# A change to a kernel

A Trainium2 kernel in Tile for eight cores. Each change is traced through the code before it is run; then its result is given, and at the end why.

## The inputs

From the reference program:

~~~python
kernel_name = 'mk_conv_preact_d2_conv_nchw512_r2_324dd7'
~~~

The reference program's inputs, by name, type and shape, before any split over the cores:

~~~text
x: bfloat16 [4, 256, 32, 32]
L0_conv_h_qkv_w: bfloat16 [256, 384]
L0_conv_h_proj_w: bfloat16 [128, 128]
L0_conv_h_proj_b: bfloat16 [128]
L0_conv_l_q_w: bfloat16 [256, 128]
L0_conv_l_kv_w: bfloat16 [256, 256]
L0_conv_l_proj_w: bfloat16 [128, 128]
L0_conv_l_proj_b: bfloat16 [128]
L1_conv_weight: bfloat16 [256, 256, 3, 3]
L1_conv_bias: bfloat16 [256]
L1_conv_mask_weight: bfloat16 [256]
L1_conv_filter: bfloat16 [256, 1]
~~~

## The kernel

This version passes the check below. Lines that stand in the diff are not repeated here, as marked.

~~~python
import numpy as np
import ml_dtypes
from concourse import mybir, bass
from concourse.libnrt import logical_to_physical_core_id, PhysicalAddress
from concourse.kernels.custom_comms.operand import get_peer_info
F32 = mybir.dt.float32
BF = mybir.dt.bfloat16
ALU = mybir.AluOpType
ACT = mybir.ActivationFunctionType
AX = mybir.AxisListType
SCALE = 32 ** (-0.5)
MAGIC = 12582912.0
PXY, IX, FL, NT = 0, 50, 66, 68
def input_shard_spec():
    return {
        "x": (("core_a", "core_b"), None, None, None),
        "L1_conv_weight": (("core_a", "core_b", "hbm"), None, None, None),
    }
def _core_table():
    t = np.zeros((2, NT), np.float32)
    for h in range(2):
# ... lines 22 to 28 stand in the diff
def _const_bf():
    hsel = np.zeros((128, 4), np.float32)
    for p in range(128):
        hsel[p, p // 32] = 1.0
    return np.concatenate([np.eye(128, dtype=np.float32), hsel], 1).astype(ml_dtypes.bfloat16)
def _const_f32():
    g = np.zeros((128, 128), np.float32)
    for p in range(128):
        g[p, (p // 8) * 8:(p // 8) * 8 + 8] = 1.0 / 8192
    return g
def _peer(arm, r):
    base = int(arm.logical) - int(arm.logical) % 8
    return get_peer_info(arm.pa, PhysicalAddress.from_phys(logical_to_physical_core_id(base + r)))
def _to(p):
    return dict(pid=p.peer_pid, routing_id=p.peer_routing_id, dma_engine_mask=p.peer_dma_mask)
def kernel(tc, ins, outs):
# ... lines 45 to 50 stand in the diff
    with tc.sbuf_pool(name="sb", bufs=1) as sb, \
            tc.psum_pool(name="pbig", bufs=2) as pbig, \
            tc.psum_pool(name="pmm", bufs=2) as pmm, \
            tc.psum_pool(name="pcv", bufs=2) as pcv:
        def mm():
            return pmm.tile([128, 512], F32, name="mm")
        def cv():
# ... lines 58 to 102 stand in the diff
            nc.vector.memset(kz[:], 0.0)
# ... lines 104 to 124 stand in the diff
            me = sb.tile([128, 2, 2], F32, name="me")
            p2 = [sb.tile([128, 16, 16], F32, name=f"p2_{ct}") for ct in range(2)]
            for ct in range(2):
                p1 = sb.tile([128, 16, 32], F32, name=f"p1_{ct}")
                v = xf[ct][:].rearrange("p (a t c) -> p a t c", t=2, c=32)
                nc.vector.tensor_tensor(out=p1[:], in0=v[:, :, 0], in1=v[:, :, 1], op=ALU.add)
                w = p1[:].rearrange("p a (b t) -> p a b t", t=2)
                nc.vector.scalar_tensor_tensor(out=p2[ct][:], in0=w[:, :, :, 0], scalar=1.0, in1=w[:, :, :, 1],
# ... lines 133 to 138 stand in the diff
            nc.vector.tensor_copy(out=gm[:], in_=gps[:, 0:4].rearrange("p (a b) -> p a b", b=2))
            rs = sb.tile([128, 2], F32, name="rs")
            nb = sb.tile([128, 2], F32, name="nb")
            nc.vector.tensor_tensor(out=rs[:], in0=gm[:, :, 0], in1=gm[:, :, 0], op=ALU.mult)
            nc.vector.tensor_tensor(out=rs[:], in0=rs[:], in1=gm[:, :, 1], op=ALU.subtract)
            rstd(rs[:], rs[:])
# ... lines 145 to 150 stand in the diff
                return ap.rearrange("p (a r c) -> p r a c", r=2, c=32)
            for ct in range(2):
                nc.vector.tensor_scalar(out=pn[ct][:], in0=p2[ct][:].rearrange("p a b -> p (a b)"), scalar1=rs4[:, ct:ct + 1],
                                        scalar2=nb[:, ct:ct + 1], op0=ALU.mult, op1=ALU.add)
            nc.scalar.activation(out=xn[1][:].rearrange("p (r a c) -> p r a c", r=2, c=32), in_=par(xo[1][:]),
                                 func=ACT.Identity, scale=rs[:, 1:2], bias=nb[:, 1:2])
            nc.vector.tensor_scalar(out=xn[0][:].rearrange("p (r a c) -> p r a c", r=2, c=32), in0=par(xo[0][:]),
                                    scalar1=rs[:, 0:1], scalar2=nb[:, 0:1], op0=ALU.mult, op1=ALU.add)
            xnv = [xn[ct][:].rearrange("p (r w c) -> p r c w", r=2, c=2) for ct in range(2)]
            kps = mm()
            for ct in range(2):
                nc.tensor.matmul(kps[:, 0:256], lhsT=wkv[:, ct, 0:128], rhs=pn[ct][:], start=ct == 0, stop=ct == 1)
# ... lines 163 to 174 stand in the diff
                    for b in range(2):
                        for i in range(2):
                            h, blk = pr * 2 + i, b2 * 2 + b
                            nc.tensor.matmul(sps[:, i * 512 + b * 256:i * 512 + (b + 1) * 256],
# ... lines 179 to 186 stand in the diff
                for blk in range(4):
                    nc.tensor.matmul(nt[c:c + 64, blk * 128:(blk + 1) * 128], lhsT=nmxw[:, blk, c:c + 64], rhs=ident,
                                     start=True, stop=True)
                nc.scalar.copy(out=qa[pr][c:c + 64], in_=nt[c:c + 64])
            pt = sb.tile([128, 2, 4, 512], BF, name="pt")
            def probs(pr):
                for kb in range(2):
                    tps = pbig.tile([128, 1024], F32, name="big")
                    for i in range(2):
                        nc.tensor.matmul(tps[:, i * 512:(i + 1) * 512], lhsT=kz[:, pr * 2 + i, kb * 128:(kb + 1) * 128],
# ... lines 197 to 254 stand in the diff
            hs = sb.tile([128, 4, 4], F32, name="hs")
            scv = scp[:, 0:64].rearrange("p (n m h) -> p n m h", n=4, m=4)
# ... lines 257 to 333 stand in the diff
                nc.vector.scalar_tensor_tensor(out=nv[:], in0=g[:, 0:1], scalar=g[:, 0:1], in1=g[:, 1:2], op0=ALU.mult, op1=ALU.subtract)
                r = sb.tile([128, 1], F32, name=f"r{ct}")
                n_ = sb.tile([128, 1], F32, name=f"n{ct}")
# ... lines 337 to 346 stand in the diff
                nc.vector.tensor_scalar(out=mu[:], in0=z[:, 2:4], scalar1=r[:], scalar2=z[:, 0:1], op0=ALU.mult, op1=ALU.mult)
                nc.vector.tensor_scalar(out=mu[:], in0=mu[:], scalar1=1.0, scalar2=32.0, op0=ALU.max, op1=ALU.min)
                nc.vector.tensor_scalar(out=mu[:], in0=mu[:], scalar1=MAGIC, scalar2=MAGIC, op0=ALU.add, op1=ALU.subtract)
                nc.vector.tensor_scalar(out=ab[ct][:, 0:18], in0=tab[:, 0:18], scalar1=mu[:, 0:1], scalar2=None, op0=ALU.subtract)
                nc.vector.tensor_scalar(out=ab[ct][:, 18:50], in0=tab[:, 18:50], scalar1=mu[:, 1:2], scalar2=None, op0=ALU.subtract)
                nc.vector.scalar_tensor_tensor(out=ab[ct][:], in0=ab[ct][:], scalar=-1.0, in1=ab[ct][:], op0=ALU.mult, op1=ALU.max)
                nc.vector.tensor_scalar(out=ab[ct][:], in0=ab[ct][:], scalar1=nmw[:, ct:ct + 1], scalar2=0.5, op0=ALU.mult, op1=ALU.add)
            mk = [sb.tile([128, 18, 32], F32, name=f"mk{ct}") for ct in range(2)]
            pm = [sb.tile([128, 18, 32], BF, name=f"pm{ct}") for ct in range(2)]
            def apply(ct, lo_, hi):
                n = hi - lo_
                nc.vector.tensor_tensor(out=mk[ct][:, lo_:hi], in0=ab[ct][:, lo_:hi].unsqueeze(2).to_broadcast([128, n, 32]),
                                        in1=ab[ct][:, 18:50].unsqueeze(1).to_broadcast([128, n, 32]), op=ALU.add)
                nc.vector.scalar_tensor_tensor(out=pm[ct][:, lo_:hi].rearrange("p q c -> p (q c)"),
                                               in0=mk[ct][:, lo_:hi].rearrange("p q c -> p (q c)"), scalar=-1.0,
                                               in1=gx[ct][:, lo_ * 32:hi * 32], op0=ALU.max, op1=ALU.mult)
                if lo_ == 0:
                    nc.vector.scalar_tensor_tensor(out=xr[ct][:, 0:18:17, 1:33], in0=pm[ct][:, 0:2], scalar=0.0,
# ... lines 365 to 383 stand in the diff
                for t in range(9):
                    nc.tensor.matmul(cvp[o][:, ph * 512:ph * 512 + 256].rearrange("p (r c) -> p r c", c=32),
# ... lines 386 to 418 stand in the diff
~~~

## The check

Each version is built for the chip and then run in the instruction-level simulator with its race detector on. The run must end, and the outputs must be finite and agree with the reference within bounds. A version can fail by a data race, a semaphore race, a deadlock, NaN or inf, wrong values, a read of memory that it has not written, or a refusal by the build. The simulator fills memory that was never written with NaN and refuses most reads of bytes that still belong to an earlier tile. Tile gives a tile its slot at its first write; tiles of one tag take their slots in the order in which the code first writes them, while other ready work may be reordered; a deadlock over slots is found when the kernel is built.

## Change 1, to the kernel above

~~~diff
--- before.py
+++ after.py
@@ -22,7 +22,7 @@
         own = h * 16 + np.arange(16) + 1
         t[h, 0:18] = np.concatenate([[own[0] - 1, own[-1] + 1], own])
         t[h, 18:50] = np.arange(32) + 1
-        t[h, IX:IX + 16] = own
+        t[h, IX:IX + 16] = np.concatenate([own[0::2], own[1::2]])
         t[h, FL] = float(h == 1)
         t[h, FL + 1] = float(h == 0)
     return t
@@ -45,6 +45,8 @@
     nc = tc.nc
     x, out = ins["x"], outs[0]
     POOL = [mybir.EngineType.Pool]
+    STORE = POOL + [mybir.EngineType.SP, mybir.EngineType.Activation]
+    ORDERED = {mybir.EngineType.Pool, mybir.EngineType.PE, mybir.EngineType.Activation, mybir.EngineType.DVE, mybir.EngineType.SP}
     bfc = nc.inline_tensor(_const_bf())
     f32c = nc.inline_tensor(_const_f32())
     ctab = nc.inline_tensor(_core_table())
@@ -58,45 +60,47 @@
             return pcv.tile([128, 512], F32, name="cv")
         wt_mine = sb.tile([128, 576], BF, name="wt_mine")
         wt = sb.tile([128, 8, 576], BF, name="wt")
-        msg = [sb.tile([128, 70], F32, name=f"msg{i}") for i in range(2)]
-        xe = [sb.tile([128, 582], F32, name=f"xe{i}") for i in range(2)]
+        msg = [sb.tile([128, 68], F32, name=f"msg{i}") for i in range(2)]
+        xe = [sb.tile([128, 580], F32, name=f"xe{i}") for i in range(2)]
         recv = [sb.tile([128, 2, 8, 256], BF, name=f"recv{i}") for i in range(2)]
         with tc.collective(replica_groups=[list(range(8))],
-                           shared_outs=[wt[:]] + [t[:, 0:70] for t in xe] + [t[:] for t in recv], sems=11) as cc:
+                           shared_outs=[wt[:]] + [t[:, 0:68] for t in xe] + [t[:] for t in recv], sems=11) as cc, \
+                tc.manual_schedule(engines=ORDERED):
             xf = [sb.tile([128, 1024], BF, name=f"xf{i}") for i in range(2)]
             for ct, q in ((0, nc.sync), (1, nc.scalar)):
                 q.dma_start(out=xf[ct][:], in_=x[0, ct * 128:(ct + 1) * 128].rearrange("c h w -> c (h w)"))
+            nc.scalar.preload_act_table_set("natural_log_exp_and_others")
+            gmat = sb.tile([128, 128], F32, name="gmat")
+            nc.sync.dma_start(out=gmat[:], in_=f32c[:])
             half = nc.sync.partition_id() % 2
             cbf = sb.tile([128, 132], BF, name="cbf")
-            nc.scalar.dma_start(out=cbf[:], in_=bfc[:])
+            nc.gpsimd.dma_start(out=cbf[:], in_=bfc[:])
             ident, hsel = cbf[:, 0:128], cbf[:, 128:132]
-            gmat = sb.tile([128, 128], F32, name="gmat")
-            nc.scalar.dma_start(out=gmat[:], in_=f32c[:])
-            nc.scalar.preload_act_table_set("natural_log_exp_and_others")
             wkv = sb.tile([128, 2, 256], BF, name="wkv")
-            nc.sync.dma_start(out=wkv[:], in_=ins["L0_conv_l_kv_w"].rearrange("(t p) c -> p t c", p=128))
+            nc.scalar.dma_start(out=wkv[:], in_=ins["L0_conv_l_kv_w"].rearrange("(t p) c -> p t c", p=128))
             xo = [sb.tile([128, 512], BF, name=f"xo{i}") for i in range(2)]
             for ct in range(2):
                 nc.sync.dma_start(out=xo[ct][:].rearrange("p (r c) -> p r c", c=32),
                                   in_=x[0, ct * 128:(ct + 1) * 128, bass.ds(half * 16, 16), :])
             wlq = sb.tile([128, 2, 128], BF, name="wlq")
-            nc.sync.dma_start(out=wlq[:], in_=ins["L0_conv_l_q_w"].rearrange("(t p) c -> p t c", p=128))
+            nc.scalar.dma_start(out=wlq[:], in_=ins["L0_conv_l_q_w"].rearrange("(t p) c -> p t c", p=128))
+            whq = sb.tile([128, 2, 384], BF, name="whq")
+            nc.sync.dma_start(out=whq[:], in_=ins["L0_conv_h_qkv_w"].rearrange("(t p) c -> p t c", p=128))
             cw = sb.tile([32, 2304], BF, name="cw")
             nc.gpsimd.dma_start(out=cw[:], in_=ins["L1_conv_weight"].rearrange("o i a b -> o (i a b)"))
-            whq = sb.tile([128, 2, 384], BF, name="whq")
-            nc.sync.dma_start(out=whq[:], in_=ins["L0_conv_h_qkv_w"].rearrange("(t p) c -> p t c", p=128))
             tab = sb.tile([128, NT], F32, name="tab")
             nc.sync.dma_start(out=tab[:], in_=ctab[bass.ds(half, 1), :].to_broadcast([128, NT]))
             wlp = sb.tile([128, 128], BF, name="wlp")
             nc.sync.dma_start(out=wlp[:], in_=ins["L0_conv_l_proj_w"][:, :])
-            small = sb.tile([128, 8], BF, name="small")
-            for k, nm in ((4, "L1_conv_mask_weight"), (2, "L1_conv_bias")):
+            whp = sb.tile([128, 128], BF, name="whp")
+            nc.sync.dma_start(out=whp[:], in_=ins["L0_conv_h_proj_w"].rearrange("(h d) c -> d h c", h=4))
+            brow = sb.tile([1, 2, 128], BF, name="brow")
+            nc.sync.dma_start(out=brow[:, 0, :], in_=ins["L0_conv_h_proj_b"].rearrange("(o p) -> o p", o=1))
+            nc.sync.dma_start(out=brow[:, 1, :], in_=ins["L0_conv_l_proj_b"].rearrange("(o p) -> o p", o=1))
+            small = sb.tile([128, 6], BF, name="small")
+            for k, nm in ((2, "L1_conv_mask_weight"), (0, "L1_conv_bias")):
                 nc.gpsimd.dma_start(out=small[:, k:k + 2], in_=ins[nm].rearrange("(t p) -> p t", p=128))
-            nc.gpsimd.dma_start(out=small[:, 6:8], in_=ins["L1_conv_filter"].rearrange("(t p) o -> p (t o)", p=128))
-            nc.gpsimd.dma_start(out=small[:, 0:1], in_=ins["L0_conv_h_proj_b"].rearrange("(p o) -> p o", o=1))
-            nc.gpsimd.dma_start(out=small[:, 1:2], in_=ins["L0_conv_l_proj_b"].rearrange("(p o) -> p o", o=1))
-            whp = sb.tile([128, 128], BF, name="whp")
-            nc.gpsimd.dma_start(out=whp[:], in_=ins["L0_conv_h_proj_w"].rearrange("(h d) c -> d h c", h=4))
+            nc.gpsimd.dma_start(out=small[:, 4:6], in_=ins["L1_conv_filter"].rearrange("(t p) o -> p (t o)", p=128))
             warm = sb.tile([128, 512], BF, name="warm")
             nc.vector.memset(warm[:], 0.0)
             kz = sb.tile([128, 4, 256], BF, name="kz")
@@ -104,21 +108,16 @@
             for h in range(4):
                 p = (h * 32 + 64) % 128
                 nc.vector.memset(kz[p:p + 1, h, :], 1.0)
-            vz = sb.tile([128, 2, 640], BF, name="vz")
-            nc.vector.memset(vz[:], 0.0)
-            for o in (64, 256):
-                nc.vector.memset(vz[:, :, o:o + 320].rearrange("p k (h c) -> p k h c", c=160)[:, :, :, 0:32], 1.0)
-            nmxw = sb.tile([128, 4, 128], BF, name="nmxw")
-            nc.vector.memset(nmxw[:], 0.0)
             xr = [sb.tile([128, 18, 34], BF, name=f"xr{i}") for i in range(2)]
             for ct in range(2):
                 nc.vector.memset(xr[ct][:, :, 0:34:33], 0.0)
-                nc.vector.memset(msg[ct][:, 3:4], 0.0)
             eps = sb.tile([128, 1], F32, name="eps")
             nc.vector.memset(eps[:], 1e-5)
             wm = pbig.tile([128, 1024], F32, name="big")
-            for k in range(10):
-                nc.tensor.matmul(wm[:, 0:512], lhsT=warm[:, 0:128], rhs=warm[:], start=True, stop=True)
+            def heat(n):
+                for k in range(n):
+                    nc.tensor.matmul(wm[:, 0:512], lhsT=warm[:, 0:128], rhs=warm[:], start=True, stop=True)
+            heat(10)
             def rstd(dst, nv):
                 nc.scalar.activation(out=dst, in_=nv, func=ACT.Ln, bias=eps[:], scale=-1.0)
                 nc.scalar.activation(out=dst, in_=dst, func=ACT.Exp, scale=-0.5)
@@ -133,6 +132,10 @@
                                                op0=ALU.mult, op1=ALU.add, accum_out=me[:, ct, 0:1])
                 sq = sb.tile([128, 1024], BF, name="sq")
                 nc.scalar.activation(out=sq[:], in_=xf[ct][:], func=ACT.Square, accum_out=me[:, ct, 1:2])
+            nmxw = sb.tile([128, 4, 128], BF, name="nmxw")
+            nc.vector.memset(nmxw[:], 0.0)
+            onesw = sb.tile([128, 512], BF, name="onesw")
+            nc.vector.memset(onesw[:], 1.0)
             gps = mm()
             nc.tensor.matmul(gps[:, 0:4], lhsT=gmat[:], rhs=me[:].rearrange("p a b -> p (a b)"), start=True, stop=True)
             gm = sb.tile([128, 2, 2], F32, name="gm")
@@ -145,6 +148,13 @@
             rs4 = sb.tile([128, 2], F32, name="rs4")
             nc.vector.scalar_tensor_tensor(out=nb[:], in0=gm[:, :, 0], scalar=-1.0, in1=rs[:], op0=ALU.mult, op1=ALU.mult)
             nc.vector.tensor_scalar(out=rs4[:], in0=rs[:], scalar1=0.25, scalar2=None, op0=ALU.mult)
+            wps = cv()
+            wpb = wps[:].bitcast(BF)
+            cwv = cw[:].rearrange("o (i t) -> o i t", t=9)
+            for ct in range(2):
+                for t in range(9):
+                    nc.tensor.transpose(wpb[:, (ct * 9 + t) * 32:(ct * 9 + t + 1) * 32],
+                                        cwv[:, ct * 128:(ct + 1) * 128, t], cbf[0:32, 0:32])
             pn = [sb.tile([128, 256], BF, name=f"pn{i}") for i in range(2)]
             xn = [sb.tile([128, 512], BF, name=f"xn{i}") for i in range(2)]
             def par(ap):
@@ -163,12 +173,21 @@
             qps = mm()
             for ct in range(2):
                 nc.tensor.matmul(qps[:], lhsT=wlq[:, ct], rhs=xn[ct][:], start=ct == 0, stop=ct == 1)
-            for h in range(4):
-                e_ = nc.vector.tensor_copy if h < 2 else nc.scalar.copy
-                e_(out=kz[h * 32:(h + 1) * 32, h, :], in_=kps[h * 32:(h + 1) * 32, 0:256])
+            nc.scalar.copy(out=wt_mine[:], in_=wpb[:, 0:576])
+            def kcopy(eng, h):
+                eng(out=kz[h * 32:(h + 1) * 32, h, :], in_=kps[h * 32:(h + 1) * 32, 0:256])
             qa = [sb.tile([128, 512], BF, name=f"qa{i}") for i in range(2)]
-            nc.vector.tensor_copy(out=qa[0][0:64], in_=qps[0:64])
-            nc.scalar.copy(out=qa[1][64:128], in_=qps[64:128])
+            kcopy(nc.vector.tensor_copy, 1)
+            kcopy(nc.scalar.copy, 0)
+            nc.vector.tensor_copy(out=qa[1][64:128], in_=qps[64:128])
+            nc.scalar.copy(out=qa[0][0:64], in_=qps[0:64])
+            qs = sb.tile([128, 512], BF, name="qs")
+            ks = sb.tile([128, 512], BF, name="ks")
+            def hproj(j, dst):
+                ps = cv()
+                for ct in range(2):
+                    nc.tensor.matmul(ps[:], lhsT=whq[:, ct, j * 128:(j + 1) * 128], rhs=xnv[ct], start=ct == 0, stop=ct == 1)
+                nc.scalar.copy(out=dst[:], in_=ps[:])
             def maxima(pr):
                 for b2 in range(2):
                     sps = pbig.tile([128, 1024], F32, name="big")
@@ -179,8 +198,10 @@
                                              lhsT=qa[pr][h * 32:(h + 1) * 32, blk * 128:(blk + 1) * 128],
                                              rhs=kz[h * 32:(h + 1) * 32, h, :], start=True, stop=True)
                     c = (pr * 64 + 64) % 128
+                    yield
                     nc.vector.tensor_reduce(out=nmxw[:, b2 * 2:b2 * 2 + 2, c:c + 64:32].rearrange("p b i -> p i b"),
                                             in_=sps[:].rearrange("p (i b k) -> p i b k", i=2, b=2), axis=AX.X, op=ALU.max, negate=True)
+                    yield
             def maxima_t(pr):
                 c = (pr * 64 + 64) % 128
                 nt = mm()
@@ -197,58 +218,39 @@
                                          rhs=qa[pr][:], start=True, stop=True)
                     nc.scalar.activation(out=pt[:, kb, pr * 2:pr * 2 + 2, :].rearrange("p h c -> p (h c)"), in_=tps[:],
                                          func=ACT.Exp, scale=SCALE)
-            rl = sb.tile([128, 512], F32, name="rl")
-            los = sb.tile([128, 512], BF, name="los")
-            def mix(pr):
-                lo = mm()
-                for i in range(2):
-                    for kb in range(2):
-                        h = pr * 2 + i
-                        nc.tensor.matmul(lo[:], lhsT=vz[:, kb, h * 128:(h + 1) * 128], rhs=pt[:, kb, h],
-                                         start=i == 0 and kb == 0, stop=i == 1 and kb == 1)
-                v, d = pr * 64, (pr * 64 + 64) % 128
-                nc.scalar.activation(out=rl[d:d + 64], in_=lo[d:d + 64], func=ACT.Ln)
-                return lo
-            def mix2(pr, lo):
-                v, d = pr * 64, (pr * 64 + 64) % 128
-                rx = sb.tile([128, 512], F32, name=f"rx{pr}")
-                nc.scalar.activation(out=rx[v:v + 64], in_=rl[d:d + 64], func=ACT.Exp, scale=-1.0)
-                nc.vector.tensor_tensor(out=los[v:v + 64], in0=lo[v:v + 64], in1=rx[v:v + 64], op=ALU.mult)
-            maxima(0)
-            qs = sb.tile([128, 512], BF, name="qs")
-            ks = sb.tile([128, 512], BF, name="ks")
-            for j, dst in ((0, qs), (1, ks)):
-                ps = cv()
-                for ct in range(2):
-                    nc.tensor.matmul(ps[:], lhsT=whq[:, ct, j * 128:(j + 1) * 128], rhs=xnv[ct], start=ct == 0, stop=ct == 1)
-                nc.scalar.copy(out=dst[:], in_=ps[:])
-            maxima_t(0)
+            m0, m1 = maxima(0), maxima(1)
+            next(m0)
+            hproj(0, qs)
+            hproj(1, ks)
+            next(m0)
+            next(m0)
+            kcopy(nc.scalar.copy, 2)
+            kcopy(nc.scalar.copy, 3)
             prod = sb.tile([128, 4, 4, 128], BF, name="prod")
             nc.vector.tensor_tensor(out=prod[:], in0=qs[:].rearrange("p (n w) -> p n w", n=4).unsqueeze(2).to_broadcast([128, 4, 4, 128]),
                                     in1=ks[:].rearrange("p (m w) -> p m w", m=4).unsqueeze(1).to_broadcast([128, 4, 4, 128]), op=ALU.mult)
-            maxima(1)
-            probs(0)
+            next(m0)
+            next(m1)
+            scp = cv()
+            for n in range(4):
+                for m in range(4):
+                    nc.tensor.matmul(scp[:, (n * 4 + m) * 4:(n * 4 + m) * 4 + 4], lhsT=prod[:, n, m], rhs=hsel, start=True, stop=True)
+            ps = cv()
+            for n in range(4):
+                for ct in range(2):
+                    nc.tensor.matmul(ps[:, n * 128:(n + 1) * 128], lhsT=xnv[ct][:, n // 2, n % 2],
+                                     rhs=whq[:, ct, 256:384], start=ct == 0, stop=ct == 1)
+            vs = sb.tile([128, 4, 128], BF, name="vs")
+            nc.scalar.copy(out=vs[:].rearrange("p m (d h) -> p m d h", h=4),
+                           in_=ps[:].rearrange("p (m h d) -> p m d h", m=4, h=4))
+            maxima_t(0)
             vps = cv()
             for kb in range(2):
                 for ct in range(2):
                     nc.tensor.matmul(vps[:, kb * 128:(kb + 1) * 128], lhsT=pn[ct][:, kb * 128:(kb + 1) * 128],
                                      rhs=wkv[:, ct, 128:256], start=ct == 0, stop=ct == 1)
-            nc.vector.tensor_copy(out=vz[:].rearrange("p k (h c) -> p k h c", c=160)[:, :, :, 0:32],
-                                  in_=vps[:, 0:256].rearrange("p (k h d) -> p k h d", k=2, h=4))
-            vs = sb.tile([128, 4, 128], BF, name="vs")
-            ps = cv()
-            for n in range(4):
-                for ct in range(2):
-                    nc.tensor.matmul(ps[:, n * 128:(n + 1) * 128], lhsT=xnv[ct][:, n // 2, n % 2],
-                                     rhs=whq[:, ct, 256:384], start=ct == 0, stop=ct == 1)
-            nc.scalar.copy(out=vs[:].rearrange("p m (d h) -> p m d h", h=4),
-                           in_=ps[:].rearrange("p (m h d) -> p m d h", m=4, h=4))
-            scp = cv()
-            for n in range(4):
-                for m in range(4):
-                    nc.tensor.matmul(scp[:, (n * 4 + m) * 4:(n * 4 + m) * 4 + 4], lhsT=prod[:, n, m], rhs=hsel, start=True, stop=True)
-            maxima_t(1)
-            probs(1)
+            vl = sb.tile([128, 2, 128], BF, name="vl")
+            nc.scalar.copy(out=vl[:].rearrange("p k c -> p (k c)"), in_=vps[:, 0:256])
             hm = sb.tile([128, 4, 4], F32, name="hm")
             e = sb.tile([128, 4, 4, 4], F32, name="e")
             a = sb.tile([128, 4, 4, 4], BF, name="a")
@@ -257,77 +259,86 @@
             nc.vector.tensor_reduce(out=hm[:], in_=scv.rearrange("p n m h -> p n h m"), axis=AX.X, op=ALU.max)
             nc.vector.tensor_tensor(out=e[:], in0=scv, in1=hm[:].unsqueeze(2).to_broadcast([128, 4, 4, 4]), op=ALU.subtract)
             nc.scalar.activation(out=e[:], in_=e[:], func=ACT.Exp, scale=SCALE)
+            next(m1)
+            next(m1)
+            probs(0)
             nc.vector.tensor_reduce(out=hs[:], in_=e[:].rearrange("p n m h -> p n h m"), axis=AX.X, op=ALU.add)
             nc.vector.reciprocal(out=hs[:], in_=hs[:])
             nc.vector.tensor_tensor(out=a[:], in0=e[:], in1=hs[:].unsqueeze(2).to_broadcast([128, 4, 4, 4]), op=ALU.mult)
             pv = [sb.tile([128, 4, 128], BF, name=f"pv{n}") for n in range(4)]
             htp = cv()
             htv = htp[:].rearrange("p (r w c) -> p r c w", r=2, c=2)
+            next(m1)
             for n in range(4):
                 nc.vector.tensor_tensor(out=pv[n][:].rearrange("p m (d h) -> p m d h", h=4),
                                         in0=vs[:].rearrange("p m (d h) -> p m d h", h=4),
                                         in1=a[:, n].unsqueeze(2).to_broadcast([128, 4, 32, 4]), op=ALU.mult)
+            maxima_t(1)
+            for n in range(4):
                 for m in range(4):
                     nc.tensor.matmul(htv[:, n // 2, n % 2], lhsT=pv[n][:, m], rhs=ident, start=m == 0, stop=m == 3)
             hts = sb.tile([128, 512], BF, name="hts")
             nc.scalar.copy(out=hts[:], in_=htp[:])
+            def project(ct, ps, w, act):
+                nc.tensor.matmul(ps[:], lhsT=brow[:, ct, :], rhs=onesw[0:1, :], start=True, stop=False)
+                nc.tensor.matmul(ps[:], lhsT=ident, rhs=par(xo[ct][:]), start=False, stop=False)
+                nc.tensor.matmul(ps[:], lhsT=w[:], rhs=act[:], start=False, stop=True)
+            own = [xe[ct][:, 68:580].rearrange("p (q c) -> p q c", c=32) for ct in range(2)]
+            def moments(ct, ps):
+                v = ps[:].rearrange("p (q c) -> p q c", c=32)
+                scr = sb.tile([128, 3, 16, 32], BF, name=f"scr{ct}")
+                nc.scalar.activation(out=own[ct].rearrange("p (a r) c -> p r a c", r=2), in_=v.rearrange("p (r a) c -> p r a c", r=2),
+                                     func=ACT.Identity, accum_out=msg[ct][:, 0:1])
+                nc.gpsimd.tensor_copy(out=msg[ct][:, 4:36], in_=own[ct][:, 15, :])
+                nc.gpsimd.tensor_copy(out=msg[ct][:, 36:68], in_=own[ct][:, 0, :])
+                nc.vector.scalar_tensor_tensor(out=scr[:, 1], in0=v, scalar=1.0, in1=tab[:, IX:IX + 16].unsqueeze(2).to_broadcast([128, 16, 32]),
+                                               op0=ALU.mult, op1=ALU.mult, accum_out=msg[ct][:, 2:3])
+                nc.vector.scalar_tensor_tensor(out=scr[:, 2], in0=v, scalar=1.0, in1=tab[:, 18:50].unsqueeze(1).to_broadcast([128, 16, 32]),
+                                               op0=ALU.mult, op1=ALU.mult, accum_out=msg[ct][:, 3:4])
+                nc.scalar.activation(out=scr[:, 0], in_=v, func=ACT.Square, accum_out=msg[ct][:, 1:2])
+            def exchange(ct):
+                for arm in tc.SwitchCoreId(POOL, n=128):
+                    p = _peer(arm, (int(arm.logical) % 8) ^ 1)
+                    cc.remote_dma(xe[ct][:, 0:68], msg[ct][:], remote_sem=cc.sems[1 + ct], **_to(p))
+                    cc.wait_inc(cc.sems[1 + ct], bin(p.peer_dma_mask).count("1"), acquire=[xe[ct][:, 0:68]])
             hpp = cv()
-            nc.tensor.matmul(hpp[:], lhsT=whp[:], rhs=hts[:], start=True, stop=True)
-            lo0 = mix(0)
-            lo1 = mix(1)
-            wps = pbig.tile([128, 1024], F32, name="big")
-            wpb = wps[:].bitcast(BF)
-            cwv = cw[:].rearrange("o (i t) -> o i t", t=9)
-            for ct in range(2):
-                for t in range(9):
-                    nc.tensor.transpose(wpb[:, (ct * 9 + t) * 32:(ct * 9 + t + 1) * 32],
-                                        cwv[:, ct * 128:(ct + 1) * 128, t], cbf[0:32, 0:32])
-            nc.scalar.copy(out=wt_mine[:], in_=wpb[:, 0:576])
+            project(0, hpp, whp, hts)
+            moments(0, hpp)
             winc = cc.remote_dma_broadcast_einops(wt[:], wt_mine[:], remote_sem=cc.sems[0], repeat="R p f -> S p R f")
             cc.wait_inc(cc.sems[0], winc, acquire=[wt[:]])
-            smf = sb.tile([128, 8], F32, name="smf")
+            smf = sb.tile([128, 6], F32, name="smf")
             nc.gpsimd.tensor_copy(out=smf[:], in_=small[:])
             nmw = sb.tile([128, 2], F32, name="nmw")
-            nc.gpsimd.tensor_scalar(out=nmw[:], in0=smf[:, 6:8], scalar1=1.0, scalar2=-2.0 / 31, op0=ALU.is_equal, op1=ALU.mult)
-            nc.gpsimd.tensor_tensor(out=nmw[:], in0=nmw[:], in1=smf[:, 4:6], op=ALU.mult)
+            nc.gpsimd.tensor_scalar(out=nmw[:], in0=smf[:, 4:6], scalar1=1.0, scalar2=-2.0 / 31, op0=ALU.is_equal, op1=ALU.mult)
+            nc.gpsimd.tensor_tensor(out=nmw[:], in0=nmw[:], in1=smf[:, 2:4], op=ALU.mult)
             wc = sb.tile([128, 2, 2, 9, 128], BF, name="wc")
             wr = wt[:].rearrange("p (h r) (c t o) -> p c h t r o", h=2, c=2, t=9)
             def reorder(ct):
                 for o in range(2):
                     for r in range(4):
                         nc.gpsimd.tensor_copy(out=wc[:, ct, o, :, r * 32:(r + 1) * 32], in_=wr[:, ct, o, :, r, :])
+            probs(1)
+            exchange(0)
+            lo, dn = mm(), mm()
+            for h in range(4):
+                for kb in range(2):
+                    nc.tensor.matmul(lo[h * 32:(h + 1) * 32], lhsT=vl[:, kb, h * 32:(h + 1) * 32], rhs=pt[:, kb, h], start=kb == 0, stop=kb == 1)
+            for h in range(4):
+                for kb in range(2):
+                    nc.tensor.matmul(dn[h * 32:(h + 1) * 32], lhsT=onesw[:, 0:32], rhs=pt[:, kb, h], start=kb == 0, stop=kb == 1)
+            rl = sb.tile([128, 512], F32, name="rl")
+            los = sb.tile([128, 512], BF, name="los")
+            nc.scalar.activation(out=rl[:], in_=dn[:], func=ACT.Ln)
+            nc.scalar.activation(out=rl[:], in_=rl[:], func=ACT.Exp, scale=-1.0)
             reorder(0)
-            own = [xe[ct][:, 70:582].rearrange("p (q c) -> p q c", c=32) for ct in range(2)]
-            def residual(ct, ps):
-                xv = xo[ct][:].rearrange("p (q c) -> p q c", c=32)
-                for r in range(2):
-                    nc.vector.scalar_tensor_tensor(out=own[ct][:, r:16:2, :], in0=ps[:, r * 256:(r + 1) * 256].rearrange("p (a c) -> p a c", c=32),
-                                                   scalar=smf[:, ct:ct + 1], in1=xv[:, r:16:2, :], op0=ALU.add, op1=ALU.add,
-                                                   accum_out=msg[ct][:, 2 * r:2 * r + 1] if r == 0 else msg[ct][:, 2:3])
-            def moments(ct):
-                nc.gpsimd.tensor_copy(out=msg[ct][:, 6:38], in_=own[ct][:, 15, :])
-                nc.gpsimd.tensor_copy(out=msg[ct][:, 38:70], in_=own[ct][:, 0, :])
-                scr = sb.tile([128, 3, 16, 32], BF, name=f"scr{ct}")
-                nc.scalar.activation(out=scr[:, 0], in_=own[ct], func=ACT.Square, accum_out=msg[ct][:, 1:2])
-                nc.vector.scalar_tensor_tensor(out=scr[:, 1], in0=own[ct], scalar=1.0, in1=tab[:, IX:IX + 16].unsqueeze(2).to_broadcast([128, 16, 32]),
-                                               op0=ALU.mult, op1=ALU.mult, accum_out=msg[ct][:, 4:5])
-                nc.vector.scalar_tensor_tensor(out=scr[:, 2], in0=own[ct], scalar=1.0, in1=tab[:, 18:50].unsqueeze(1).to_broadcast([128, 16, 32]),
-                                               op0=ALU.mult, op1=ALU.mult, accum_out=msg[ct][:, 5:6])
-            def exchange(ct):
-                for arm in tc.SwitchCoreId(POOL, n=128):
-                    p = _peer(arm, (int(arm.logical) % 8) ^ 1)
-                    cc.remote_dma(xe[ct][:, 0:70], msg[ct][:], remote_sem=cc.sems[1 + ct], **_to(p))
-                    cc.wait_inc(cc.sems[1 + ct], bin(p.peer_dma_mask).count("1"), acquire=[xe[ct][:, 0:70]])
             gx = [sb.tile([128, 576], F32, name=f"gx{ct}") for ct in range(2)]
             ab = [sb.tile([128, 50], F32, name=f"ab{ct}") for ct in range(2)]
             def mask(ct):
-                gp = mm()
+                gp = cv()
                 for k, src in enumerate((msg[ct], xe[ct])):
-                    for j in range(2):
-                        nc.tensor.matmul(gp[:, 0:2], lhsT=gmat[:], rhs=src[:, 2 * j:2 * j + 2], start=k + j == 0, stop=k + j == 2)
-                s = sb.tile([128, 6], F32, name=f"s{ct}")
-                nc.vector.tensor_tensor(out=s[:], in0=msg[ct][:, 0:6], in1=xe[ct][:, 0:6], op=ALU.add)
-                nc.vector.tensor_tensor(out=s[:, 0:1], in0=s[:, 0:1], in1=s[:, 2:3], op=ALU.add)
+                    nc.tensor.matmul(gp[:, 0:2], lhsT=gmat[:], rhs=src[:, 0:2], start=k == 0, stop=k == 1)
+                s = sb.tile([128, 4], F32, name=f"s{ct}")
+                nc.vector.tensor_tensor(out=s[:], in0=msg[ct][:, 0:4], in1=xe[ct][:, 0:4], op=ALU.add)
                 g = sb.tile([128, 2], F32, name=f"g{ct}")
                 nc.vector.tensor_scalar(out=g[:], in0=gp[:, 0:2], scalar1=1.0, scalar2=None, op0=ALU.mult)
                 nv = sb.tile([128, 1], F32, name=f"nv{ct}")
@@ -337,10 +348,10 @@
                 rstd(r[:], nv[:])
                 z = sb.tile([128, 4], F32, name=f"z{ct}")
                 nc.vector.scalar_tensor_tensor(out=z[:, 0:1], in0=g[:, 0:1], scalar=-1024.0, in1=s[:, 0:1], op0=ALU.mult, op1=ALU.add)
-                nc.vector.scalar_tensor_tensor(out=z[:, 2:4], in0=g[:, 0:1].to_broadcast([128, 2]), scalar=-16896.0, in1=s[:, 4:6],
+                nc.vector.scalar_tensor_tensor(out=z[:, 2:4], in0=g[:, 0:1].to_broadcast([128, 2]), scalar=-16896.0, in1=s[:, 2:4],
                                                op0=ALU.mult, op1=ALU.add)
                 nc.vector.scalar_tensor_tensor(out=n_[:], in0=g[:, 0:1], scalar=-1.0, in1=r[:], op0=ALU.mult, op1=ALU.mult)
-                nc.scalar.activation(out=gx[ct][:], in_=xe[ct][:, 6:582], func=ACT.Identity, scale=r[:], bias=n_[:])
+                nc.scalar.activation(out=gx[ct][:], in_=xe[ct][:, 4:580], func=ACT.Identity, scale=r[:], bias=n_[:])
                 nc.vector.tensor_scalar(out=z[:, 0:1], in0=z[:, 0:1], scalar1=r[:], scalar2=1e-9, op0=ALU.mult, op1=ALU.max)
                 nc.vector.reciprocal(out=z[:, 0:1], in_=z[:, 0:1])
                 mu = sb.tile([128, 2], F32, name=f"mu{ct}")
@@ -365,19 +376,6 @@
                                                    in1=tab[:, FL:FL + 2].unsqueeze(2).to_broadcast([128, 2, 32]), op0=ALU.max, op1=ALU.mult)
                     lo_ = 2
                 nc.vector.tensor_scalar(out=xr[ct][:, lo_ - 1:hi - 1, 1:33], in0=pm[ct][:, lo_:hi], scalar1=0.0, scalar2=None, op0=ALU.max)
-            residual(0, hpp)
-            moments(0)
-            exchange(0)
-            mix2(0, lo0)
-            mix2(1, lo1)
-            lpp = mm()
-            nc.tensor.matmul(lpp[:], lhsT=wlp[:], rhs=los[:], start=True, stop=True)
-            residual(1, lpp)
-            moments(1)
-            exchange(1)
-            mask(0)
-            apply(0, 0, 18)
-            reorder(1)
             cvp = [pbig.tile([128, 1024], F32, name="big") for o in range(2)]
             def conv(ct, o, ph):
                 r0, n = ph * 8, 8
@@ -386,33 +384,43 @@
                                      lhsT=wc[:, ct, o, t],
                                      rhs=xr[ct][:, r0 + t // 3:r0 + t // 3 + n, t % 3:t % 3 + 32],
                                      start=ct == 0 and t == 0, stop=ct == 1 and t == 8)
-            for ph in range(2):
-                conv(0, 0, ph)
+            mask(0)
+            nc.vector.tensor_tensor(out=los[:], in0=lo[:], in1=rl[:], op=ALU.mult)
+            lpp = mm()
+            project(1, lpp, wlp, los)
+            apply(0, 0, 18)
+            moments(1, lpp)
+            exchange(1)
+            reorder(1)
+            conv(0, 0, 0)
+            conv(0, 1, 0)
+            conv(0, 0, 1)
             mask(1)
-            for ph in range(2):
-                conv(0, 1, ph)
+            conv(0, 1, 1)
             apply(1, 0, 11)
             fin = sb.tile([128, 2, 2, 256], BF, name="fin")
+            pieces = [(ph, o) for ph in range(2) for o in range(2)]
             for ph in range(2):
                 for o in range(2):
                     conv(1, o, ph)
                 if ph == 0:
                     apply(1, 11, 18)
                 for o in range(2):
-                    nc.vector.scalar_tensor_tensor(out=fin[:, o, ph], in0=cvp[o][:, ph * 512:ph * 512 + 256], scalar=smf[:, 2 + o:3 + o],
-                                                   in1=xe[o][:, 70 + ph * 256:70 + (ph + 1) * 256], op0=ALU.add, op1=ALU.add)
-                    k = 3 + (ph * 2 + o) * 2
-                    for arm in tc.SwitchCoreId(POOL + [mybir.EngineType.SP, mybir.EngineType.Activation], n=128):
+                    nc.vector.scalar_tensor_tensor(out=fin[:, o, ph], in0=cvp[o][:, ph * 512:ph * 512 + 256], scalar=smf[:, o:o + 1],
+                                                   in1=xe[o][:, 68 + ph * 256:68 + (ph + 1) * 256], op0=ALU.add, op1=ALU.add)
+                    for arm in tc.SwitchCoreId(POOL, n=128):
                         r = int(arm.logical) % 8
-                        cc.remote_dma(recv[o][:, ph, r], fin[:, o, ph], remote_sem=cc.sems[k + r // 4], **_to(_peer(arm, 0)))
-                        if r == 0:
-                            for g in range(2):
-                                n = 0
-                                for s_ in range(4 * g, 4 * g + 4):
-                                    src = PhysicalAddress.from_phys(logical_to_physical_core_id(int(arm.logical) + s_))
-                                    n += bin(get_peer_info(src, arm.pa).peer_dma_mask).count("1")
-                                cc.wait_inc(cc.sems[k + g], n, acquire=[recv[o][:, ph, 4 * g:4 * g + 4]])
-                                e_ = nc.sync if g == 0 else nc.scalar
-                                for b in range(2 * g, 2 * g + 2):
-                                    e_.dma_start(out=out[b, o * 128:(o + 1) * 128].rearrange("c (h r) w -> c h (r w)", h=2)[:, :, ph * 256:(ph + 1) * 256],
-                                                 in_=recv[o][:, ph, 2 * b:2 * b + 2])
+                        cc.remote_dma(recv[o][:, ph, r], fin[:, o, ph], remote_sem=cc.sems[3 + (ph * 2 + o) * 2 + r // 4], **_to(_peer(arm, 0)))
+            for arm in tc.SwitchCoreId(STORE, n=128):
+                if int(arm.logical) % 8 == 0:
+                    for ph, o in pieces:
+                        for g in range(2):
+                            n = 0
+                            for s_ in range(4 * g, 4 * g + 4):
+                                src = PhysicalAddress.from_phys(logical_to_physical_core_id(int(arm.logical) + s_))
+                                n += bin(get_peer_info(src, arm.pa).peer_dma_mask).count("1")
+                            cc.wait_inc(cc.sems[3 + (ph * 2 + o) * 2 + g], n, acquire=[recv[o][:, ph, 4 * g:4 * g + 4]])
+                            e_ = nc.sync if g == 0 else nc.scalar
+                            for b in range(2 * g, 2 * g + 2):
+                                e_.dma_start(out=out[b, o * 128:(o + 1) * 128].rearrange("c (h r) w -> c h (r w)", h=2)[:, :, ph * 256:(ph + 1) * 256],
+                                             in_=recv[o][:, ph, 2 * b:2 * b + 2])
~~~

### Trace

1. The diff in order.
 - `_core_table`: `IX` row indices reordered to evens, then odds.
 - Setup: `STORE` and `ORDERED` added; `tc.manual_schedule(engines=ORDERED)` joins the collective; `msg` 70→68 and `xe` 582→580 columns.
 - Loads change queues; `brow` [1,2,128] is new; `small` goes 8→6 columns.
 - `vz` and the `msg` column-3 memset go; `nmxw` moves; `onesw` is new.
 - Weight transposes move early into a `cv` tile; `kcopy`, `hproj` and generator `maxima` appear.
 - `mix`/`mix2` become `lo`, `dn`, `vl`, `rl`; `residual` becomes `project` on PE; `moments` reads PSUM.
 - `gp` moves from `mm` to `cv`; the tail reorders conv, and sends are split from stores.

2. Does the forced order lock the tag "big" (two slots)? First writes run `wm`, m0 block 0, m0 block 1, m1 block 0, m1 block 1, tps0, tps1, two tiles of `probs(1)`, then `cvp`. The generator yields after the matmuls and after the reduce.
 - The first `next(m0)` fills block 0, the second reduces it, the third fills block 1, the fourth reduces it. `next(m1)` then fills m1 block 0.
 - Later two `next(m1)` calls reduce block 0 and fill block 1. `probs(0)` follows while block 1 is still unreduced.
 - So tps1 on PE may have to await the reduce that the last `next(m1)` puts on DVE. DVE before it holds `hs`, `reciprocal` and the `a` multiply, which need the ACT Exp of `e`. That Exp precedes the `probs(0)` Exps on ACT and needs only `scp`.
 - The reduce itself needs the m1 block 1 matmuls, ahead of tps1 on PE. No edge returns to tps1, so the wait ends.

3. Tag "cv" (two slots): `wps`, two `hproj`, `scp`, the V `ps`, `vps`, `htp`, `hpp`, `gp`, `gp`. The suspect is `vps`, issued while `scp` has readers later in the text.
 - Taking `ps`'s slot needs the ACT copy to `vs`, which precedes `vl`. Taking `scp`'s slot needs DVE's `hm` reduce and `e` subtract, behind only `prod` and the m0 reduce. Neither needs `vps`.
 - `gp` of `mask(0)` needs `htp` or `hpp`; `hts` and `moments(0)` are both earlier on their engines.

4. Tag "mm": `gps`, `kps`, `qps`, `nt`, `nt`, `lo`, `dn`, `lpp`. The first `nt` may need `kps`, last read by `kcopy(nc.scalar.copy, 2)` and 3, placed ahead of `maxima_t(0)`. `lpp` may need `lo` or `dn`; the `los` multiply and the Ln both come earlier. Closed.

5. Who fills `kz` and `qa` before each read? m0 uses heads 0 and 1 with `qa[0][0:64]`: `kcopy` 1 and 0 and the ACT copy precede. m1 uses heads 2 and 3 with `qa[1][64:128]`; the DVE copy and `kcopy` 2, 3 precede `next(m1)`. `probs` reads all of `qa[pr]`; the other half comes from `maxima_t(pr)`. `maxima_t(0)` follows both m0 reduces, and `maxima_t(1)` follows the last `next(m1)`. `nmxw` is zeroed on DVE before any reduce.

6. Low-frequency mix. `lo[h * 32:(h + 1) * 32]` with `vl[:, kb, h*32...]`: M=32, starts 0, 32, 64, 96, K=128. Four `start` groups share a bank; does one clear another's bits? The Trainium skill's PSUM page gives the cleared region as the bank times the quadrants written, so each head keeps its own. It also allows column tiles in one bank. `vl` is (k, h d), matching `vps`. `onesw[:, 0:32]` copies each denominator onto its 32 partitions. Ln then Exp with scale -1 gives 1/dn, and dn is positive because it sums exponentials. The old `vz` with stride 160 and slice 128 also placed head h at partition 32h.

7. `project`: `brow[:, ct, :]` is [1,128], `onesw[0:1, :]` is [1,512], both bf16 at partition 0: one contraction row adds bias p to every column. Then `ident` times `par(xo[ct])`, 2·8·32 = 512 columns with even rows first, then the weight matmul.
 - Could the K=1 and K=128 writes collide as row tiles? Both include row group 0, so neither is a disjoint row tile running beside the other; TensorE matmuls complete in program order.
 - `xn` was stored (r a c), so `hpp` and `lpp` have that layout too. The first matmul alone has `start`.
 - `brow` rows 0 and 1 are h and l biases, matching ct 0 and 1.

8. `moments`: the ACT Identity writes `own` row 2a+r from PSUM row (r,a), un-permuting it. The old residual wrote `r:16:2` from the same halves. `scr[:, 1]` weights permuted PSUM rows by `IX`, now own[0::2], own[1::2]: first row own[0], row 7 own[14], row 8 own[1], last own[15]. Columns are unpermuted.
 - ACT and DVE both read one PSUM bank; Tile serialises same-bank access by different engines.
 - `msg` 0 sum, 1 square, 2 row, 3 column, 4:36 row 15, 36:68 row 0: all 68 written, so the deleted memset leaves no hole. The Pool copies touch SBUF only.

9. `mask` consumers. `gp` is two fp32 matmuls over columns 0:2, `start` k=0, `stop` k=1. The earlier form added sum halves in columns 0 and 2; now sum is whole. `s[:, 2:4]` carries row and column moments into `z[:, 2:4]`. `gx` reads `xe[4:580]`, 576 = 18·32. `fin` reads from 68, up to 68+512 = 580. `small`: bias 0:2, mask weight 2:4, filter 4:6; `nmw` uses 4:6 and 2:4, `fin` uses `smf[:, o]`.

10. Transposes: `wpb` is 1024 bf16 columns in one bank, 18·32 = 576 used, each run even and 64-byte aligned. `cw` and `cbf` come by Pool DMAs before. The copy to `wt_mine` precedes the broadcast.

11. Cross-core order on Pool: `moments(0)` copies, broadcast, wait on sem 0, `smf`, `exchange(0)`, `reorder(0)`, `moments(1)` copies, `exchange(1)`, `reorder(1)`, four sends, then core 0's waits. Every core sends before it waits, in the same sequence. `mask(0)` follows `exchange(0)` on all cores, and its ACT work needs nothing from `lpp`.
 - Semaphores 3+(ph·2+o)·2+g span 3..10, inside 11; each gets four sources once, and the count loop covers the same four. The sends use r // 4, the waits g. Each `recv` slice has its own `acquire` before its stores. Moving all waits after all sends removes no increment.

12. DVE and ACT late order: `los` follows the `mask(0)` chain; `apply(0, 0, 18)` precedes `moments(1)`, whose sums await `lpp`. PE runs `project(1)` before `conv(0, 0, 0)`, and `conv` waits on `reorder(0)` and `xr`. `mask(1)`'s `gp` matmuls sit behind three convs that await only ct 0 data. `reorder(1)` on Pool precedes ct 1 convs. No loop appears. SBUF loses `vz` (2560 B) and both `rx`, and gains `onesw`, `vl` and `brow`, so space does not grow.

13. Weighing: no definite fault was met. The riskiest new access is tps1 of `probs(0)` against the unreduced m1 tile; it closes by the following `next(m1)`, whose reduce depends on nothing behind tps1. The internals of `manual_schedule` are the residual doubt. A pass is forecast.

Verdict before the run: it passes the check (chance of passing: 80 in 100).

### Result

The version passed the check.

## Why change 1 passed

A near version read memory that it had not written, or went out of bounds:

~~~text
concourse.bass_interp.WorkerFailure: Worker process crashed during simulation: 3 (exit code 1), 5 (exit code 1), 7 (exit code 1), 8 (exit code 1)
Worker 3 raised RuntimeError: Attempt to read data for sbuf tensor msg0_111 (id: 8) accessed memory that's partially uninitialized
(The other workers' errors are in this exception's `raised`, and on stderr.)
~~~

From that version to this one:

~~~diff
--- before.py
+++ after.py
@@ -61,9 +61,9 @@
         wt_mine = sb.tile([128, 576], BF, name="wt_mine")
         wt = sb.tile([128, 8, 576], BF, name="wt")
-        msg = [sb.tile([128, 70], F32, name=f"msg{i}") for i in range(2)]
-        xe = [sb.tile([128, 582], F32, name=f"xe{i}") for i in range(2)]
+        msg = [sb.tile([128, 68], F32, name=f"msg{i}") for i in range(2)]
+        xe = [sb.tile([128, 580], F32, name=f"xe{i}") for i in range(2)]
         recv = [sb.tile([128, 2, 8, 256], BF, name=f"recv{i}") for i in range(2)]
         with tc.collective(replica_groups=[list(range(8))],
-                           shared_outs=[wt[:]] + [t[:, 0:70] for t in xe] + [t[:] for t in recv], sems=11) as cc, \
+                           shared_outs=[wt[:]] + [t[:, 0:68] for t in xe] + [t[:] for t in recv], sems=11) as cc, \
                 tc.manual_schedule(engines=ORDERED):
             xf = [sb.tile([128, 1024], BF, name=f"xf{i}") for i in range(2)]
@@ -284,5 +284,5 @@
                 nc.tensor.matmul(ps[:], lhsT=ident, rhs=par(xo[ct][:]), start=False, stop=False)
                 nc.tensor.matmul(ps[:], lhsT=w[:], rhs=act[:], start=False, stop=True)
-            own = [xe[ct][:, 70:582].rearrange("p (q c) -> p q c", c=32) for ct in range(2)]
+            own = [xe[ct][:, 68:580].rearrange("p (q c) -> p q c", c=32) for ct in range(2)]
             def moments(ct, ps):
                 v = ps[:].rearrange("p (q c) -> p q c", c=32)
@@ -290,6 +290,6 @@
                 nc.scalar.activation(out=own[ct].rearrange("p (a r) c -> p r a c", r=2), in_=v.rearrange("p (r a) c -> p r a c", r=2),
                                      func=ACT.Identity, accum_out=msg[ct][:, 0:1])
-                nc.gpsimd.tensor_copy(out=msg[ct][:, 6:38], in_=own[ct][:, 15, :])
-                nc.gpsimd.tensor_copy(out=msg[ct][:, 38:70], in_=own[ct][:, 0, :])
+                nc.gpsimd.tensor_copy(out=msg[ct][:, 4:36], in_=own[ct][:, 15, :])
+                nc.gpsimd.tensor_copy(out=msg[ct][:, 36:68], in_=own[ct][:, 0, :])
                 nc.vector.scalar_tensor_tensor(out=scr[:, 1], in0=v, scalar=1.0, in1=tab[:, IX:IX + 16].unsqueeze(2).to_broadcast([128, 16, 32]),
                                                op0=ALU.mult, op1=ALU.mult, accum_out=msg[ct][:, 2:3])
@@ -300,6 +300,6 @@
                 for arm in tc.SwitchCoreId(POOL, n=128):
                     p = _peer(arm, (int(arm.logical) % 8) ^ 1)
-                    cc.remote_dma(xe[ct][:, 0:70], msg[ct][:], remote_sem=cc.sems[1 + ct], **_to(p))
-                    cc.wait_inc(cc.sems[1 + ct], bin(p.peer_dma_mask).count("1"), acquire=[xe[ct][:, 0:70]])
+                    cc.remote_dma(xe[ct][:, 0:68], msg[ct][:], remote_sem=cc.sems[1 + ct], **_to(p))
+                    cc.wait_inc(cc.sems[1 + ct], bin(p.peer_dma_mask).count("1"), acquire=[xe[ct][:, 0:68]])
             hpp = cv()
             project(0, hpp, whp, hts)
@@ -352,5 +352,5 @@
                                                op0=ALU.mult, op1=ALU.add)
                 nc.vector.scalar_tensor_tensor(out=n_[:], in0=g[:, 0:1], scalar=-1.0, in1=r[:], op0=ALU.mult, op1=ALU.mult)
-                nc.scalar.activation(out=gx[ct][:], in_=xe[ct][:, 6:582], func=ACT.Identity, scale=r[:], bias=n_[:])
+                nc.scalar.activation(out=gx[ct][:], in_=xe[ct][:, 4:580], func=ACT.Identity, scale=r[:], bias=n_[:])
                 nc.vector.tensor_scalar(out=z[:, 0:1], in0=z[:, 0:1], scalar1=r[:], scalar2=1e-9, op0=ALU.mult, op1=ALU.max)
                 nc.vector.reciprocal(out=z[:, 0:1], in_=z[:, 0:1])
@@ -408,5 +408,5 @@
                 for o in range(2):
                     nc.vector.scalar_tensor_tensor(out=fin[:, o, ph], in0=cvp[o][:, ph * 512:ph * 512 + 256], scalar=smf[:, o:o + 1],
-                                                   in1=xe[o][:, 70 + ph * 256:70 + (ph + 1) * 256], op0=ALU.add, op1=ALU.add)
+                                                   in1=xe[o][:, 68 + ph * 256:68 + (ph + 1) * 256], op0=ALU.add, op1=ALU.add)
                     for arm in tc.SwitchCoreId(POOL, n=128):
                         r = int(arm.logical) % 8
~~~

The easiest place to break was the message layout. `exchange` sends the whole of `msg[ct][:]`, so every one of its columns must be written on the sending core first. The change replaces `residual`, which wrote accumulators into columns 0 and 2, and deletes the `memset` of `msg[ct][:, 3:4]`. `moments` now fills four statistics: the sum in 0:1, the square sum in 1:2, the row moment in 2:3, the column moment in 3:4.

What keeps it right is `msg[ct][:, 4:36]` and `msg[ct][:, 36:68]` in a tile of 68 columns: 4 + 32 + 32 = 68, no gap. The receiver agrees: `xe[ct][:, 0:68]` is the landing area, `gx` reads `4:580` (576 = 18·32), and `own` starts at 68.

The near version kept 70 columns and copied the rows to `6:38` and `38:70`, with the same four statistics. Columns 4 and 5 then had no writer. Its message, `sbuf tensor msg0_111` "partially uninitialized", fits the send of `msg[0]`, the only reader of those two columns, since the later reads take 0:2 and 0:4. The rule, that a read of unwritten bytes is refused, comes from the check and the message.

On a chip. No chip run of this version is shown, and a pass in the simulator leaves that open.

The trace in hindsight. The forecast was right. Step 8 decided it: "all 68 written, so the deleted memset leaves no hole"; step 9 matched the receiver's offsets. The closing step named tps1 of `probs(0)` as the riskiest access, whereas the near version failed in `msg`.

False words: step 11 lists "wait on sem 0" and "core 0's waits" in Pool's order and says "Every core sends before it waits"; `cc.wait_inc` by default executes nothing and itself holds no engine; later accesses to the acquired buffers wait. The conclusion there survives.

Step 12's "SBUF loses `vz` (2560 B) and both `rx`" recounts correctly at 2·640·2 bytes. The doubt about `manual_schedule` rested on unseen internals; the pass settles it for this build and simulator only.

To carry over. When a change repacks a message that is sent whole, add up the written column ranges against the tile's width, and check that the landing slice and every reader's offset moved with them.
